# Vector-engine schedule at the end of a batch: residual, LayerNorm statistics and expert choice inside the attention loop

A Trainium2 kernel in raw Bass, reviewed for correctness before it was run.

## The reference

~~~python
import numpy as np
import jax
import jax.numpy as jnp
def _softmax(x, axis=-1):
    return jax.nn.softmax(x, axis=axis)
def _gelu(x):
    return jax.nn.gelu(x, approximate=True)
def _silu(x):
    return jax.nn.silu(x)
def _sigmoid(x):
    return jax.nn.sigmoid(x)
def _layernorm(x, axis=-1, eps=1e-05):
    m = jnp.mean(x, axis=axis, keepdims=True)
    v = jnp.var(x, axis=axis, keepdims=True)
    return (x - m) / jnp.sqrt(v + eps)
def _scatter_add(tgt, idx, src, axis=0):
    return tgt.at[idx].add(src)
def _segment_sum(src, seg, n):
    return jax.ops.segment_sum(src, seg, n)
kernel_name = 'mk_seq_postln_d1_jaxref_r8_7190a7'
def setup_inputs(seed: int=0):
    np.random.seed(seed)
    _w = jnp.asarray
    def _L0_attn_setup():
        import jax, jax.numpy as jnp
        import numpy as np
        B, T, C, H = (2, 256, 128, 16)
        R = 32
        LORA_SCALE = 0.5
        HD = C // H
        def lora_linear(x, w, b, la, lb):
            return x @ w.T + b + LORA_SCALE * (x @ la.T @ lb.T)
        key = jax.random.key(seed)
        ks = jax.random.split(key, 8)
        std = 0.02
        return {'x': jax.random.normal(ks[0], (B, T, C), jnp.float32), 'w_attn': jax.random.normal(ks[1], (3 * C, C), jnp.float32) * std, 'b_attn': jnp.zeros((3 * C,), jnp.float32), 'la_attn': jax.random.normal(ks[2], (R, C), jnp.float32) * std, 'lb_attn': jax.random.normal(ks[3], (3 * C, R), jnp.float32) * std, 'w_proj': jax.random.normal(ks[4], (C, C), jnp.float32) * std, 'b_proj': jnp.zeros((C,), jnp.float32), 'la_proj': jax.random.normal(ks[5], (R, C), jnp.float32) * std, 'lb_proj': jax.random.normal(ks[6], (C, R), jnp.float32) * std}
    _L0_attn_in = _L0_attn_setup()
    def _L0_ffn_setup():
        import jax, jax.numpy as jnp
        import numpy as np
        NUM_EXPERTS = 8
        TOP_K = 2
        B, T, D, F = (4, 256, 128, 352)
        key = jax.random.key(seed)
        ks = jax.random.split(key, 5)
        return {'x': jax.random.normal(ks[0], (B, T, D), dtype=jnp.float32), 'router_w': jax.random.normal(ks[1], (D, NUM_EXPERTS), dtype=jnp.float32) * 0.02, 'gate_proj': jax.random.normal(ks[2], (NUM_EXPERTS, D, F), dtype=jnp.float32) * 0.02, 'up_proj': jax.random.normal(ks[3], (NUM_EXPERTS, D, F), dtype=jnp.float32) * 0.02, 'down_proj': jax.random.normal(ks[4], (NUM_EXPERTS, F, D), dtype=jnp.float32) * 0.02}
    _L0_ffn_in = _L0_ffn_setup()
    _d = {'L0_attn_x': _L0_attn_in['x'], 'L0_attn_w_attn': _L0_attn_in['w_attn'], 'L0_attn_b_attn': _L0_attn_in['b_attn'], 'L0_attn_la_attn': _L0_attn_in['la_attn'], 'L0_attn_lb_attn': _L0_attn_in['lb_attn'], 'L0_attn_w_proj': _L0_attn_in['w_proj'], 'L0_attn_b_proj': _L0_attn_in['b_proj'], 'L0_attn_la_proj': _L0_attn_in['la_proj'], 'L0_attn_lb_proj': _L0_attn_in['lb_proj'], 'L0_ffn_router_w': _L0_ffn_in['router_w'], 'L0_ffn_gate_proj': _L0_ffn_in['gate_proj'], 'L0_ffn_up_proj': _L0_ffn_in['up_proj'], 'L0_ffn_down_proj': _L0_ffn_in['down_proj']}
    _x0 = _d['L0_attn_x']
    _d['L0_attn_x'] = jax.random.normal(jax.random.fold_in(jax.random.key(seed), 1), (4, 512, 128), dtype=_x0.dtype)
    del _x0
    return _d
def reference(L0_attn_x, L0_attn_w_attn, L0_attn_b_attn, L0_attn_la_attn, L0_attn_lb_attn, L0_attn_w_proj, L0_attn_b_proj, L0_attn_la_proj, L0_attn_lb_proj, L0_ffn_router_w, L0_ffn_gate_proj, L0_ffn_up_proj, L0_ffn_down_proj):
    def _L0_attn_ref(x, w_attn, b_attn, la_attn, lb_attn, w_proj, b_proj, la_proj, lb_proj):
        import jax, jax.numpy as jnp
        import numpy as np
        B, T, C, H = (2, 256, 128, 16)
        R = 32
        LORA_SCALE = 0.5
        HD = C // H
        def lora_linear(x, w, b, la, lb):
            return x @ w.T + b + LORA_SCALE * (x @ la.T @ lb.T)
        Bsz, Tlen, Cdim = x.shape
        qkv = lora_linear(x, w_attn, b_attn, la_attn, lb_attn)
        q, k, v = jnp.split(qkv, 3, axis=2)
        rs = lambda t: t.reshape(Bsz, Tlen, H, HD).transpose(0, 2, 1, 3)
        q, k, v = (rs(q), rs(k), rs(v))
        att = jnp.einsum('bhqd,bhkd->bhqk', q, k) * (1.0 / np.sqrt(HD))
        causal = jnp.tril(jnp.ones((Tlen, Tlen), dtype=bool))
        att = jnp.where(causal[None, None], att, -jnp.inf)
        att = jax.nn.softmax(att, axis=-1)
        y = jnp.einsum('bhqk,bhkd->bhqd', att, v)
        y = y.transpose(0, 2, 1, 3).reshape(Bsz, Tlen, Cdim)
        return lora_linear(y, w_proj, b_proj, la_proj, lb_proj)
    def _L0_ffn_ref(x, router_w, gate_proj, up_proj, down_proj):
        import jax, jax.numpy as jnp
        import numpy as np
        NUM_EXPERTS = 8
        TOP_K = 2
        B, T, D, F = (4, 256, 128, 352)
        scores = jnp.einsum('btd,de->bte', x, router_w).astype(jnp.float32)
        probs = jax.nn.softmax(scores, axis=-1)
        routing_weights, routing_idx = jax.lax.top_k(probs, TOP_K)
        routing_weights = (routing_weights / jnp.sum(routing_weights, axis=-1, keepdims=True)).astype(x.dtype)
        one_hot = jax.nn.one_hot(routing_idx, NUM_EXPERTS, dtype=x.dtype)
        expert_w = jnp.einsum('btke,btk->bte', one_hot, routing_weights)
        dispatched = jnp.einsum('btd,btke->bted', x, one_hot)
        gate = jnp.einsum('bted,edf->btef', dispatched, gate_proj)
        up = jnp.einsum('bted,edf->btef', dispatched, up_proj)
        acts = jax.nn.silu(gate) * up
        expert_out = jnp.einsum('btef,efd->bted', acts, down_proj)
        return jnp.einsum('bted,bte->btd', expert_out, expert_w)
    x = L0_attn_x
    x = _layernorm(x + _L0_attn_ref(x, L0_attn_w_attn, L0_attn_b_attn, L0_attn_la_attn, L0_attn_lb_attn, L0_attn_w_proj, L0_attn_b_proj, L0_attn_la_proj, L0_attn_lb_proj), axis=-1)
    x = _layernorm(x + _L0_ffn_ref(x, L0_ffn_router_w, L0_ffn_gate_proj, L0_ffn_up_proj, L0_ffn_down_proj), axis=-1)
    return x
_drawn_inputs = setup_inputs
def setup_inputs(seed=0):
    import zlib
    import numpy as np
    out = dict(_drawn_inputs(seed))
    spreads = {'L0_attn_b_attn': (0.0, 0.398), 'L0_attn_b_proj': (0.0, 0.1)}
    factors = {'L0_attn_w_attn': 8.0,
     'L0_attn_la_attn': 8.0,
     'L0_attn_lb_attn': 8.0,
     'L0_attn_la_proj': 8.0,
     'L0_attn_lb_proj': 8.0,
     'L0_ffn_router_w': 8.0,
     'L0_ffn_gate_proj': 8.0,
     'L0_ffn_up_proj': 8.0,
     'L0_ffn_down_proj': 8.0}
    for name, (base, spread) in spreads.items():
        noise = np.random.default_rng([zlib.crc32(name.encode()), seed]).standard_normal(out[name].shape)
        drawn = base * np.exp(spread * noise) if base else spread * noise
        out[name] = jnp.asarray(drawn.astype(out[name].dtype))
    for name, factor in factors.items():
        out[name] = (out[name] * factor).astype(out[name].dtype)
    return out
~~~

## The kernel before

This version passed the check below.

Parts that the change does not touch are left out, as marked.

~~~python
from contextlib import ExitStack
import concourse.bass as bass
from concourse import mybir
ALU = mybir.AluOpType
ACT = mybir.ActivationFunctionType
F32 = mybir.dt.float32
BF16 = mybir.dt.bfloat16
I32 = mybir.dt.int32
U32 = mybir.dt.uint32
AX_X = mybir.AxisListType.X
P = 128
def causal_attention_then_top2_experts(
    nc: bass.Bass,
    x: bass.AP, w_attn: bass.AP, b_attn: bass.AP, la_attn: bass.AP, lb_attn: bass.AP,
    w_proj: bass.AP, b_proj: bass.AP, la_proj: bass.AP, lb_proj: bass.AP,
    router_w: bass.AP, gate_proj: bass.AP, up_proj: bass.AP, down_proj: bass.AP,
    out: bass.AP, parts_scratch: bass.AP, rows_scratch: bass.AP, chosen_scratch: bass.AP,
):
    B, T, C = x.shape
    H = 16
    D = C // H
    LORA_R = la_attn.shape[0]
    LORA_SCALE = 0.5
    SCALE = float(D) ** -0.5
    EPS = 1e-5
    NEG = -3.0e38
    E = router_w.shape[1]
    F = gate_proj.shape[2]
    TOKENS = B * T
    NT = TOKENS // P
    TB = T // P
    HQ = 4
    QPB = H // HQ
    G = B * QPB
    PARTS = 3
    PRODUCTS = 6
    Q_SLOTS = ((0, 3, 0), (3, 2, 1), (5, 1, 2))
    K_SLOTS = ((0, 3, None), (3, 2, None), (5, 1, None))
    HALF = P // 2
    FC = [(c, min(P, F - c)) for c in range(0, F, P)]
    NFC = len(FC)
    REGION = TOKENS + 2 * P
    MAX_TILES = TOKENS // P
    ET = (2 * TOKENS + E * (P - 1)) // P
    ROW = C + 2
    NO_ROW = 1 << 20
    ONE_ONE = 0x3F803F80
    RING = 8
    OUT_RING = 4
    POOL_ADDS = (1, 2)
# ... lines 51 to 54 left out
    with ExitStack() as ctx:
        def sb(name, shape, dt=F32):
            return ctx.enter_context(nc.sbuf_tensor(name, shape, dt))
        def pb(name, shape, dt=F32):
            return ctx.enter_context(nc.psum_tensor(name, shape, dt))
        def sem(name):
            return ctx.enter_context(nc.semaphore(name))
        X = sb("X", [P, NT, C])
        WA = sb("WA", [P, 3, C])
        WP = sb("WP", [P, C])
        LB = sb("LB", [P, 4, LORA_R])
        LA = sb("LA", [LORA_R, 2, C])
        lbT = sb("lbT", [LORA_R, 4, P])
        WT = sb("WT", [P, 3, C])
        WPT = sb("WPT", [P, C])
        RW = sb("RW", [P, E])
# ... lines 71 to 81 left out
        PW = [(TB - kb) * P for kb in range(TB)]
        POFF = [HQ * sum(PW[:kb]) for kb in range(TB)]
# ... lines 84 to 89 left out
        EARLY = 8 * T
# ... lines 91 to 114 left out
        Y = reuse(TB, C)
        yT = reuse(T)
        XR = reuse(TB, C)
# ... lines 118 to 163 left out
        GUW = free[:, 0:2 * E * F].rearrange("p (e w f) -> p e w f", e=E, w=2)
        DW = free[:, 2 * E * F:2 * E * F + E * NFC * C].rearrange("p (e k c) -> p e k c", e=E, k=NFC)
# ... lines 166 to 177 left out
        pvo = pb("pvo", [P, T])
        misc = pb("misc", [P, T])
        miscb = misc[:, :].bitcast(BF16)
        lb_loaded, w_loaded, late_loaded = sem("lb_loaded"), sem("w_loaded"), sem("late_loaded")
        x_loaded = [sem(f"x_loaded{b}") for b in range(B)]
# ... lines 183 to 189 left out
        qsplit, ksplit, split_chain = sem("qsplit"), sem("ksplit"), sem("split_chain")
        parts_stored = [[sem(f"parts_stored{s}{b}") for b in range(B)] for s in range(2)]
        stacks_loaded = sem("stacks_loaded")
        scores_for_max, max_done = sem("scores_for_max"), sem("max_done")
        scores_for_exp, exp_done = sem("scores_for_exp"), sem("exp_done")
        mchain, mparts_ready = sem("mchain"), sem("mparts_ready")
        mT_full, mT_copied = sem("mT_full"), sem("mT_copied")
        maxrows = [sem("maxrows0"), sem("maxrows1")]
        selected, vst_ready = sem("selected"), sem("vst_ready")
        pv_done, pvs_copied = sem("pv_done"), sem("pvs_copied")
        yT_full, rl_ready, y_done = sem("yT_full"), sem("rl_ready"), sem("y_done")
        pool_passed, dve_passed = sem("pool_passed"), sem("dve_passed")
        xb_ready, lists_ready = sem("xb_ready"), sem("lists_ready")
        fT_full, fT_out, proj_full = sem("fT_full"), sem("fT_out"), sem("proj_full")
        dchain = sem("dchain")
        residual_added, stats_ready, veps_ready, rstd_ready = sem("residual_added"), sem("stats_ready"), sem("veps_ready"), sem("rstd_ready")
        x1_ready, x1T_full, x1T_out = sem("x1_ready"), sem("x1T_full"), sem("x1T_out")
        router_full, scores_copied, hot_ready, gap_ready, egap_ready = sem("router_full"), sem("scores_copied"), sem("hot_ready"), sem("gap_ready"), sem("egap_ready")
        prefix_full, place_ready, numbered, scattered = sem("prefix_full"), sem("place_ready"), sem("numbered"), sem("scattered")
        fills_ready, tables_ready, filled = sem("fills_ready"), sem("tables_ready"), sem("filled")
        experts_loaded = sem("experts_loaded")
        xg_loaded = [sem(f"xg_loaded{i}") for i in range(RING)]
        xgT_full, xgT_ready = sem("xgT_full"), sem("xgT_ready")
        gate_full, gu_full, silu_done, h_ready = sem("gate_full"), sem("gu_full"), sem("silu_done"), sem("h_ready")
        hT_full, hT_ready, y_full, ys_ready = sem("hT_full"), sem("hT_ready"), sem("y_full"), sem("ys_ready")
        y_scattered = [sem(f"y_scattered{i}") for i in range(RING)]
        back_loaded = [sem(f"back_loaded{i}") for i in range(B)]
        first_added, shift_ready, norm2, last_half, out_stored = sem("first_added"), sem("shift_ready"), sem("norm2"), sem("last_half"), sem("out_stored")
        S_UNITS = [(3, 0, 2), (3, 2, 2), (2, 0, 2), (2, 2, 2), (1, 0, 4), (0, 0, 4)]
        T_UNITS = [(0, 0, 2), (0, 2, 2), (1, 0, 2), (1, 2, 2), (2, 0, 4), (3, 0, 4)]
        NU = len(S_UNITS)
        MASKED_FROM = G - 2
        PV_AT = ((0, 1, 2), (0, 1, 1))
# ... lines 223 to 232 left out
        W_DMAS = 3
        LATE_DMAS = 4
        STACK_DMAS = 2 * 2 * 16
        LOOP_FROM = 8
        LOOP_ENDS = LOOP_FROM + (ET - 1 - LOOP_FROM) // RING * RING
# ... lines 238 to 247 left out
        def _(sp):
# ... lines 249 to 277 left out
            def store_maxrows(g, par):
                sp.wait_ge(mT_copied, g + 1)
                for h in range(HQ):
                    sp.dma_start(Qs[HALF * (h % 2):HALF * (h % 2) + PARTS, bass.ds(g, 1), h // 2, :],
                                 mT[PARTS * h:PARTS * (h + 1), par, :]).then_inc(maxrows[par], 16)
            for b in range(2):
# ... lines 284 to 302 left out
            for e in range(0, E, 2):
                at = sp.value_load(fill_row[0:1, e:e + 1], min_val=e * REGION, max_val=e * REGION + TOKENS)
                sp.dma_start(rows_scratch[bass.ds(at, 2 * P), :].rearrange("(p a) c -> p (a c)", a=2),
                             fill[:, :, :].rearrange("p a c -> p (a c)")).then_inc(filled, 16)
            sp.wait_ge(tables_ready, 1)
            def first_row(j):
                return sp.value_load(row_of[0:1, bass.ds(j, 1)], min_val=0, max_val=E * REGION - P)
            def load_rows(j, ring, at=None):
                if at is None:
                    at = first_row(j)
                sp.dma_start(xg[:, ring, :], rows_scratch[bass.ds(at, P), :]).then_inc(xg_loaded[ring], 16)
            first_rows = [first_row(j) for j in range(4)]
            sp.wait_ge(scattered, 16 + 2 * TB * B * 16)
# ... lines 316 to 338 left out
        def _(pool):
# ... lines 340 to 412 left out
            def inverse_deviation(b):
                wait_counted(stats_ready, b + 1)
                pool.tensor_scalar(veps[:, :], mv[:, :, 1], EPS, None, ALU.add).then_inc(veps_ready, 1)
                pool.wait_ge(veps_ready, b + 1)
                pool.tensor_tensor(rstd[:, :], veps[:, :], minus_half[:, :], ALU.pow).then_inc(rstd_ready, 1)
            def number_rows(b):
                wait_counted(scattered, 16 + 2 * TB * 16 * b)
# ... lines 420 to 422 left out
                pool.tensor_copy(rows[:, 1, :, 0:C], rows[:, 0, :, 0:C])
                pool.tensor_copy(X[:, bass.ds(b * TB, TB), :], rows[:, 0, :, 0:C]).then_inc(numbered, 1)
            def scatter_rows(b, j, t):
                if j == 0 and t == 0:
# ... lines 427 to 430 left out
            def step(g, k, end=None, chosen_before=None, scores=True):
# ... lines 432 to 437 left out
                pool.tensor_copy(vst[:, par].rearrange("p t h d -> p (t h d)"),
                                 V9[:, bass.ds(g, 1)].rearrange("p g t h d -> p (g t h d)")).then_inc(vst_ready, 1)
                for kb in range(TB):
                    if selects:
# ... lines 442 to 469 left out
            def scatter_results(j, ring):
                wait_counted(ys_ready, j + 1)
                pool.indirect_dma_start(chosen_scratch, bass.IndirectOffsetOnAxis(xg[:, ring, C:C + 1].bitcast(U32), 0),
                                        ys[:, ring % OUT_RING, :], None, bounds_check=2 * TOKENS - 1,
                                        oob_is_err=False).then_inc(y_scattered[ring], 16)
# ... lines 475 to 479 left out
            def last_deviation(b):
                pool.wait_ge(stats_ready, B + b + 1)
                pool.tensor_scalar(veps2[:, b], mv2[:, b, :, 1], EPS, None, ALU.add).then_inc(veps_ready, 1)
                pool.wait_ge(veps_ready, B + b + 1)
                pool.tensor_tensor(rstd2[:, b], veps2[:, b], minus_half[:, :], ALU.pow).then_inc(rstd_ready, 1)
            for b in POOL_ADDS:
                pool.wait_ge(back_loaded[b], 32)
                xb = X[:, b * TB:(b + 1) * TB, :].rearrange("p t c -> p (t c)")
                pool.tensor_tensor(xb, xb, back[:, b, 0].rearrange("p t c -> p (t c)"), ALU.add).then_inc(first_added, 1)
            for b in range(B):
                last_deviation(b)
        @block.scalar
        def _(act):
# ... lines 493 to 496 left out
            for b in range(B):
                act.wait_ge(xT_full, b + 1)
                if b >= 2:
                    act.wait_ge(v_full, b - 1)
                act.activation(xT[:, b % 2, :], misc[:, :], ACT.Copy).then_inc(xT_out, 1)
                for s, full, split, done in ((0, q_full, qsplit, q_out), (1, k_full, ksplit, k_out)):
                    act.wait_ge(full, b + 1)
# ... lines 504 to 518 left out
            def copy_yT(b):
                act.wait_ge(fT_full, b + 1)
                act.activation(yT[:, :], misc[:, :], ACT.Copy).then_inc(fT_out, 1)
            def copy_x1(b):
                act.wait_ge(x1T_full, b + 1)
                act.activation(x1T[:, :], misc[:, :], ACT.Copy).then_inc(x1T_out, 1)
            def copy_scores(b):
                act.wait_ge(router_full, b + 1)
                act.activation(sc[:, :, :].rearrange("p t e -> p (t e)"), misc[:, 0:TB * E], ACT.Copy).then_inc(scores_copied, 1)
            def exp_gap(b):
                act.wait_ge(gap_ready, b + 1)
# ... lines 530 to 571 left out
            for e in range(1, E, 2):
                at = act.value_load(fill_row[0:1, e:e + 1], min_val=e * REGION, max_val=e * REGION + TOKENS)
                act.dma_start(rows_scratch[bass.ds(at, 2 * P), :].rearrange("(p a) c -> p (a c)", a=2),
                              fill[:, :, :].rearrange("p a c -> p (a c)")).then_inc(filled, 16)
            def silu(s, two):
# ... lines 577 to 601 left out
                    last = act.activation(tile, tile, ACT.Identity, bias=shift2[:, b, t:t + 1], scale=rstd2[:, b, t:t + 1])
                last.then_inc(norm2, 1)
        @block.vector
        def _(dve):
            chain = [0]
            def link(instruction, carried=False):
                instruction.then_inc(dchain, 1)
                chain[0] += 1
                if loop[0] is None:
                    dve.wait_ge(dchain, chain[0])
                else:
                    dve.wait_ge(dchain, loop[0] * LINKS + chain[0])
                    if carried:
                        dve.sem_inc(dve_passed, 1)
            loop = [None]
            LINKS = 10
            dve.memset(blank_k[:, :, :].rearrange("p a t -> p (a t)").bitcast(F32), 0.0)
            dve.memset(blank_q[:, :].bitcast(F32), 0.0).then_inc(blanks_ready, 1)
            dve.wait_ge(blanks_ready, 1)
            for a in range(2):
                last = dve.memset(blank_k[HALF * a:HALF * a + PARTS, a, :], 1.0)
            last.then_inc(blanks_ready, 1)
            dve.wait_ge(blanks_ready, 2)
            def blank(b):
                for c in range(2):
                    dve.tensor_copy(Ks[:, QPB * b:QPB * (b + 1), 2 * c:2 * c + 2, :].rearrange("p g h t -> p g (h t)"),
                                    blank_k[:, :, :].rearrange("p (o a) t -> p o (a t)", o=1).broadcast_to([P, QPB, 2 * T]))
                dve.tensor_copy(Qs[:, QPB * b:QPB * (b + 1)].rearrange("p g c t -> p (g c) t"),
                                blank_q[:, :].rearrange("p (o t) -> p o t", o=1).broadcast_to([P, 2 * QPB, T])).then_inc(blanked[b], 1)
            blank(0)
            dve.memset(pvo[:, :], 0.0)
# ... lines 633 to 639 left out
            for b in range(B):
# ... lines 641 to 651 left out
                for t in range(TB):
                    last = dve.tensor_tensor(V9[:, QPB * b:QPB * (b + 1), t, :, 0:D],
                                             slot[1][:, T + t * C:T + (t + 1) * C].rearrange("p (i h d) -> p i h d", i=QPB, h=HQ),
                                             bv_rows[:, :].rearrange("p (i h d) -> p i h d", i=QPB, h=HQ), ALU.add)
                last.then_inc(v_out, 1)
                if b == 0:
# ... lines 658 to 666 left out
            def normalize(g, i):
                dve.wait_ge(yT_full, g + 1)
                v = misc[:, :].rearrange("p (t h e) -> p t h e", t=TB, h=HQ)
                dve.reciprocal(rl[:, :, :], v[:, :, :, D]).then_inc(rl_ready, 1)
                dve.wait_ge(rl_ready, g + 1)
                dve.tensor_tensor(Y[:, :, i * HQ * D:(i + 1) * HQ * D].rearrange("p t (h d) -> p t h d", h=HQ), v[:, :, :, 0:D],
                                  rl[:, :, :].rearrange("p t (h a) -> p t h a", a=1).broadcast_to([P, TB, HQ, D]),
                                  ALU.mult).then_inc(y_done, 1)
            def statistics(src, mean_variance):
                for t in range(TB):
                    last = dve.bn_stats(stats[:, t, :], src[:, t, :])
                link(last, carried=True)
                for t in range(TB):
                    last = dve.bn_aggr(mean_variance[:, t, :], stats[:, t, :])
                last.then_inc(stats_ready, 1)
            def residual(b):
                dve.wait_ge(proj_full, b + 1)
                dve.tensor_tensor(XR[:, :, :].rearrange("p t c -> p (t c)"), misc[:, :],
                                  X[:, bass.ds(b * TB, TB), :].rearrange("p t c -> p (t c)"), ALU.add).then_inc(residual_added, 1)
            def residual_statistics(b):
                dve.wait_ge(residual_added, b + 1)
                statistics(XR, mv)
            def normed(b):
                dve.wait_ge(rstd_ready, b + 1)
                dve.wait_ge(scattered, 16 + 2 * TB * 16 * b)
                for t in range(TB):
                    last = dve.tensor_scalar(rows[:, 0, t, 0:C], XR[:, t, :], mv[:, t, 0:1], rstd[:, t:t + 1],
                                             ALU.subtract, ALU.mult)
                last.then_inc(x1_ready, 1)
            def choose(b):
                dve.wait_ge(scores_copied, b + 1)
                if not isinstance(b, int):
                    dve.sem_inc(dve_passed, 1)
                for t in range(TB):
                    last = dve.max(top[:, t, :], sc[:, t, :])
                link(last, carried=True)
                for t in range(TB):
                    last = dve.max_index(topi[:, t, :], top[:, t, :], sc[:, t, :])
                dve.tensor_tensor(gap[:, :], top[:, :, 1], top[:, :, 0], ALU.subtract).then_inc(gap_ready, 1)
                link(last)
                link(dve.tensor_copy(topf[:, :, :].rearrange("p j t -> p t j"), topi[:, :, 0:2]))
                for j in range(2):
                    last = dve.tensor_tensor(hot[:, j], lanes[:, :, :],
                                             topf[:, j, :].rearrange("p (t a) -> p t a", a=1).broadcast_to([P, TB, E]), ALU.is_equal)
                link(last)
                link(dve.tensor_tensor(hots[:, :, :], hot[:, 0], hot[:, 1], ALU.add))
                with nc.allow_low_precision(reason="counts up to four are exact in bf16"):
                    dve.tensor_reduce(hot_sum[:, :], hots[:, :, :].rearrange("p t e -> p e t"), AX_X, ALU.add).then_inc(hot_ready, 1)
            def place_rows(b):
                dve.wait_ge(egap_ready, b + 1)
                link(dve.tensor_scalar(gap[:, :], egap[:, :], 1.0, None, ALU.add))
                link(dve.reciprocal(gap[:, :], gap[:, :]))
                dve.tensor_copy(rows[:, 0, :, C + 1], gap[:, :])
                dve.tensor_tensor(rows[:, 1, :, C + 1], gap[:, :], egap[:, :], ALU.mult)
                dve.wait_ge(prefix_full, b + 1)
                for j in range(2):
                    last = dve.tensor_tensor(ranks[:, j], hot[:, j], misc[:, 0:TB * E].rearrange("p (t e) -> p t e", e=E), ALU.mult)
                link(last)
                if isinstance(b, int):
                    dve.tensor_copy(count[:, :], misc[:, TB * E:TB * E + E])
                link(dve.tensor_reduce(rank[:, :, :], ranks[:, :, :, :], AX_X, ALU.add))
                dve.tensor_tensor(carry[:, :], carry[:, :], hot_sum[:, :], ALU.add)
                dve.scalar_tensor_tensor(out=place[:, :, :], in0=topf[:, :, :], scalar=float(REGION), in1=rank[:, :, :],
                                         op0=ALU.mult, op1=ALU.add).then_inc(place_ready, 1)
            def step(g, k, end=None, scores=True, pv=True):
                par = k % 2
                for u in range(NU):
                    if scores:
                        row_max(g + 2, par, u, (2 * u) % 3)
                    if end is not None and k == 3:
                        if u == 0:
                            residual_statistics(end)
                        if u == 1:
                            normed(end)
                        if u == 4:
                            choose(end)
                    if u == (2 if k == 2 and end is not None else 4) and pv:
                        normalize(g - 1, (k + 1) % 4)
                    if end is not None and k == 2 and u == 5:
                        residual(end)
                    if end is not None and k == 3 and u == 5:
                        place_rows(end)
            for g in range(2):
                for u in range(NU):
                    row_max(g, g, u, (NU * g + u) % 3)
            step(0, 2, pv=False)
            for s in range(2):
                dve.wait_ge(parts_stored[s][B - 1], 16 * PARTS)
            step(1, 3)
            dve.wait_ge(xb_ready, 1)
            dve.wait_ge(lists_ready, 1)
            with dve.Fori(0, B - 1) as b:
                loop[0] = b
                chain[0] = 0
                for k in range(4):
                    step(4 * b + 2 + k, k, end=b)
                assert chain[0] == LINKS, chain[0]
            loop[0] = None
            chain[0] = LINKS * (B - 1)
            step(14, 0, scores=False)
            step(15, 1, scores=False)
            normalize(15, 3)
            residual(B - 1)
            residual_statistics(B - 1)
            normed(B - 1)
            choose(B - 1)
            place_rows(B - 1)
            link(dve.tensor_tensor(fill_f[:, :], count[:, :], region_f[:, :], ALU.add))
            dve.tensor_copy(fill_row[:, :], fill_f[:, :]).then_inc(fills_ready, 1)
            link(dve.tensor_tensor(over[:, :, :], count[:, :].rearrange("p (e a) -> p e a", a=1).broadcast_to([P, E, MAX_TILES]),
                                   steps16[:, :, :], ALU.is_gt))
            link(dve.tensor_reduce(ntiles[:, :], over[:, :, :], AX_X, ALU.add))
            link(dve.tensor_tensor(prod8[:, :, :], lower[:, :, :], ntiles[:, :].rearrange("p (a e) -> p a e", a=1).broadcast_to([P, E, E]), ALU.mult))
            link(dve.tensor_reduce(ends[:, :], prod8[:, :, :], AX_X, ALU.add))
            link(dve.tensor_tensor(past[:, :, :], tile_no[:, :, :], ends[:, :].rearrange("p (a e) -> p a e", a=1).broadcast_to([P, ET, E]), ALU.is_ge))
            link(dve.tensor_tensor(pastn[:, :, :], past[:, :, :], ntiles[:, :].rearrange("p (a e) -> p a e", a=1).broadcast_to([P, ET, E]), ALU.mult))
            dve.tensor_reduce(expert_f[:, :], past[:, :, :], AX_X, ALU.add)
            link(dve.tensor_reduce(first_f[:, :], pastn[:, :, :], AX_X, ALU.add))
            link(dve.tensor_tensor(first_f[:, :], tile_no[:, :, 0], first_f[:, :], ALU.subtract))
            link(dve.tensor_scalar(behind[:, :], first_f[:, :], -1.0, ntiles[:, E - 1:E], ALU.mult, ALU.add))
            link(dve.tensor_tensor(behind[:, :], behind[:, :], past[:, :, E - 1], ALU.mult))
            link(dve.tensor_tensor(first_f[:, :], first_f[:, :], behind[:, :], ALU.add))
            link(dve.tensor_scalar(expert_f[:, :], expert_f[:, :], float(E - 1), None, ALU.min))
            link(dve.tensor_scalar(first_f[:, :], first_f[:, :], float(P), None, ALU.mult))
            dve.tensor_copy(expert_of[:, :], expert_f[:, :])
            dve.scalar_tensor_tensor(out=row_of[:, :], in0=expert_f[:, :], scalar=float(REGION), in1=first_f[:, :],
                                     op0=ALU.mult, op1=ALU.add).then_inc(tables_ready, 1)
            def copy_xT(j, two):
                dve.wait_ge(xgT_full, j + 1)
                if not isinstance(j, int) or j >= 2:
                    dve.wait_ge(gu_full, j - 1)
                dve.tensor_copy(xgT[:, two, :], misc[:, 0:P]).then_inc(xgT_ready, 1)
            def copy_hT(j, two):
                dve.wait_ge(hT_full, j + 1)
# ... lines 801 to 819 left out
            def shift(b):
                dve.wait_ge(rstd_ready, B + b + 1)
                dve.scalar_tensor_tensor(out=shift2[:, b], in0=mv2[:, b, :, 0], scalar=-1.0, in1=rstd2[:, b],
                                         op0=ALU.mult, op1=ALU.mult).then_inc(shift_ready, 1)
            for b in range(B):
# ... lines 825 to 827 left out
                else:
                    dve.wait_ge(back_loaded[b], 32)
                    link(dve.tensor_tensor(xb, xb, back[:, b, 0].rearrange("p t c -> p (t c)"), ALU.add))
                link(dve.tensor_tensor(xb, xb, back[:, b, 1].rearrange("p t c -> p (t c)"), ALU.add))
                statistics(X[:, b * TB:(b + 1) * TB, :], mv2[:, b])
                if b:
# ... lines 834 to 840 left out
        def _(pe):
            def transpose_x(b):
# ... lines 843 to 845 left out
                for t in range(TB):
                    last = pe.transpose(misc[:, t * P:(t + 1) * P], X[:, b * TB + t, :], identf[:, :])
                last.then_inc(xT_full, 1)
            pe.wait_ge(ident_ready, 1)
# ... lines 850 to 879 left out
            def scores_q(g, u, n):
# ... lines 881 to 883 left out
                for h in range(0, heads, per_bank):
                    pe.matmul(v[:, h:h + per_bank, qb * P:(qb + 1) * P], identb[:, :], maskb[:, 0:per_bank, :],
                              start=True, stop=False, skip_group_check=True)
                    for j in range(h, h + per_bank):
                        head = h0 + j
                        last = pe.matmul(v[:, j, :], Qs[:, bass.ds(g, 1), head // 2, qb * P:(qb + 1) * P],
                                         Ks[:, bass.ds(g, 1), head, 0:(qb + 1) * P],
                                         start=False, stop=True, skip_group_check=True)
                last.then_inc(scores_for_max, 1)
            def scores_k(g, u, n, masked):
# ... lines 894 to 900 left out
                for j in range(heads):
                    head = h0 + j
                    last = pe.matmul(v[:, j, :], Ks[:, bass.ds(g, 1), head, kb * P:(kb + 1) * P],
                                     Qs[:, bass.ds(g, 1), head // 2, kb * P:T], start=not masked, stop=True,
                                     skip_group_check=masked)
                last.then_inc(scores_for_exp, 1)
# ... lines 907 to 925 left out
            def transpose_pv(g):
                pe.wait_ge(pvs_copied, g + 1)
                for t in range(TB):
                    last = pe.transpose(misc[:, t * P:(t + 1) * P], pvs[:, t * P:(t + 1) * P], identf[:, :])
                last.then_inc(yT_full, 1)
            def transpose_y(b):
                pe.wait_ge(y_done, QPB * b + QPB)
                for t in range(TB):
                    last = pe.transpose(misc[:, t * P:(t + 1) * P], Y[:, t, :], identf[:, :])
                last.then_inc(fT_full, 1)
            def project(b):
                pe.wait_ge(fT_out, b + 1)
                for t in range(TB):
                    last = pe.matmul(misc[:, t * C:(t + 1) * C], yT[:, t * P:(t + 1) * P], WPT[:, :], start=True, stop=True)
                last.then_inc(proj_full, 1)
            def transpose_x1(b):
                pe.wait_ge(x1_ready, b + 1)
                for t in range(TB):
                    last = pe.transpose(misc[:, t * P:(t + 1) * P], rows[:, 0, t, 0:C], identf[:, :])
                last.then_inc(x1T_full, 1)
            def route(b):
                pe.wait_ge(x1T_out, b + 1)
                for t in range(TB):
                    last = pe.matmul(misc[:, t * E:(t + 1) * E], x1T[:, t * P:(t + 1) * P], RW[:, :], start=True, stop=True)
                last.then_inc(router_full, 1)
            def count_before(b):
                pe.wait_ge(hot_ready, b + 1)
                pe.matmul(misc[:, 0:TB * E], before[:, :], hots[:, :, :].rearrange("p t e -> p (t e)"), start=True, stop=False, skip_group_check=True)
                for t in range(TB - 1):
                    n = TB - 1 - t
                    pe.matmul(misc[:, (t + 1) * E:TB * E].rearrange("p (t e) -> p t e", e=E), onesb[:, :],
                              hots[:, t:t + 1, :].broadcast_to([P, n, E]), start=False, stop=False, skip_group_check=True)
                pe.matmul(misc[:, 0:TB * E].rearrange("p (t e) -> p t e", e=E), onesb[:, :],
                          carry[:, :].rearrange("p (a e) -> p a e", a=1).broadcast_to([P, TB, E]), start=False, stop=False, skip_group_check=True)
                pe.matmul(misc[:, TB * E:TB * E + E], onesb[:, :], carry[:, :], start=False, stop=False, skip_group_check=True)
                pe.matmul(misc[:, TB * E:TB * E + E], onesb[:, :], hot_sum[:, :], start=False, stop=True,
                          skip_group_check=True).then_inc(prefix_full, 1)
            def step(g, k, end=None, scores=True, exps=True, maxrows_=True):
# ... lines 964 to 967 left out
                for u in range(NU):
# ... lines 969 to 982 left out
                            pe.wait_ge(max_done, NU * G)
                            pe.wait_ge(exp_done, NU * g + u - 2)
                        scores_k(g, u, (2 * u + 1) % 3, masked=not scores)
                    if not first:
                        for kb in range(1, TB):
                            if u == PV_AT[k == 2 and last4][kb - 1]:
                                weighted_values(g - 1, 1 - par, kb)
                    if u == (1 if scores else 0) and maxrows_:
                        if static and g <= 1:
                            pe.wait_ge(mT_copied, g + 1)
                        else:
                            pe.wait_ge(y_done, g - 1)
                            if k == 0 and not scores:
                                pe.wait_ge(place_ready, B - 1)
                            if k == 3 and last4:
                                pe.wait_ge(residual_added, end + 1)
                        transpose_max(g + 1, 1 - par)
                    if u == 2 and last4 and k == 3:
                        pe.wait_ge(mT_copied, g + 2)
                        transpose_x1(end)
                    if u == 3 and last4 and k == 3:
                        route(end)
                    if u == 4 and last4 and k == 3:
                        pe.wait_ge(scores_copied, end + 1)
                        transpose_pv(g - 1)
                    if u == (2 if k == 2 and last4 else 3) and not first and not (last4 and k == 3):
                        if maxrows_:
                            pe.wait_ge(mT_copied, g + 2)
                        else:
                            pe.wait_ge(y_done, g - 1)
                        transpose_pv(g - 1)
# ... lines 1014 to 1038 left out
            step(1, 3)
            pe.wait_ge(lists_ready, 1)
            with pe.Fori(0, B - 1) as b:
                pe.wait_ge(stacks_loaded, STACK_DMAS * b + 2 * STACK_DMAS)
                for k in range(4):
                    step(4 * b + 2 + k, k, end=b)
            pe.wait_ge(mask_ready, 1)
            step(14, 0, scores=False)
            step(15, 1, scores=False, maxrows_=False)
            for kb in range(1, TB):
                weighted_values(15, 1, kb)
            pe.wait_ge(y_done, 15)
            transpose_pv(15)
            transpose_y(B - 1)
            project(B - 1)
            pe.wait_ge(residual_added, B)
            transpose_x1(B - 1)
            route(B - 1)
            pe.wait_ge(scores_copied, B)
            count_before(B - 1)
            def transpose_rows(j, ring):
                if isinstance(j, int):
                    pe.wait_ge(xg_loaded[ring], 16 * (j // RING + 1))
                else:
                    pe.wait_ge(xg_loaded[ring], 16 * ((j - ring) // RING + 1))
                if not isinstance(j, int) or j >= 1:
                    pe.wait_ge(xgT_ready, j)
                pe.transpose(misc[:, 0:P], xg[:, ring, 0:C], identf[:, :]).then_inc(xgT_full, 1)
            def gate_up(s, two, e):
                pe.wait_ge(xgT_ready, s + 1)
                if not isinstance(s, int) or s >= 2:
                    pe.wait_ge(h_ready, s - 1)
                for w, full in enumerate((gate_full, gu_full)):
                    pe.matmul(slot[two][:, w * T:w * T + F], xgT[:, two, :],
                              GUW[:, bass.ds(e, 1), w, :].rearrange("p e f -> p (e f)"), start=True, stop=True).then_inc(full, 1)
            def transpose_hidden(j, two):
                pe.wait_ge(h_ready, j + 1)
# ... lines 1076 to 1078 left out
            def down(j, two, e):
# ... lines 1080 to 1082 left out
                for k, (f0, fn) in enumerate(FC):
                    last = pe.matmul(pvo[:, 0:C], hT[0:fn, two, k, :], DW[0:fn, bass.ds(e, 1), k, :].rearrange("p e c -> p (e c)"),
                                     start=(k == 0), stop=(k == NFC - 1))
                last.then_inc(y_full, 1)
            def expert_number(j):
                return pe.value_load(expert_of[0:1, bass.ds(j, 1)], min_val=0, max_val=E - 1)
            experts = {}
            def expert_step(s, m):
# ... lines 1091 to 1113 left out
_INS = ['L0_attn_x', 'L0_attn_w_attn', 'L0_attn_b_attn', 'L0_attn_la_attn', 'L0_attn_lb_attn', 'L0_attn_w_proj',
        'L0_attn_b_proj', 'L0_attn_la_proj', 'L0_attn_lb_proj', 'L0_ffn_router_w', 'L0_ffn_gate_proj',
        'L0_ffn_up_proj', 'L0_ffn_down_proj']
_OUTS = [((4, 512, 128), 'float32')]
def kernel(**inputs):
# ... lines 1119 to 1124 left out
    for name in _INS:
        a = _np.ascontiguousarray(inputs[name])
        arrays[f"in_{name}_dram"] = a
        args.append(nc.dram_tensor(f"in_{name}_dram", a.shape, _mybir.dt.from_np(a.dtype), kind="ExternalInput").ap())
    for i, (shape, dtype) in enumerate(_OUTS):
        dt = _mybir.dt.from_np(_np.dtype(dtype))
        args.append(nc.dram_tensor(f"out_{i}_dram", shape, dt, kind="ExternalOutput").ap())
    args.append(nc.dram_tensor("parts_scratch", (4, 2, 128 * 6, 512), _mybir.dt.bfloat16).ap())
    args.append(nc.dram_tensor("rows_scratch", (8 * (2048 + 256), 130), _mybir.dt.float32).ap())
    args.append(nc.dram_tensor("chosen_scratch", (2 * 2048, 128), _mybir.dt.float32).ap())
# ... lines 1135 to 1138 left out
~~~

## The change

The change joins the residual add and the LayerNorm statistics into one step at the end of the loop trip's third step (k 2, u 5), so that GpSimd can start the inverse deviation earlier. The add becomes a link of the VectorE chain semaphore, so `residual_added` goes away and TensorE waits on `stats_ready` before it writes `misc` again. The top-2 choice moves one unit earlier, from `u == 4` to `u == 3`, to give the routing work after it more time. `LINKS` grows from 10 to 11 to count the added link.

~~~diff
--- before.py
+++ after.py
@@ -201,9 +201,9 @@
         pool_passed, dve_passed = sem("pool_passed"), sem("dve_passed")
         xb_ready, lists_ready = sem("xb_ready"), sem("lists_ready")
         fT_full, fT_out, proj_full = sem("fT_full"), sem("fT_out"), sem("proj_full")
         dchain = sem("dchain")
-        residual_added, stats_ready, veps_ready, rstd_ready = sem("residual_added"), sem("stats_ready"), sem("veps_ready"), sem("rstd_ready")
+        stats_ready, veps_ready, rstd_ready = sem("stats_ready"), sem("veps_ready"), sem("rstd_ready")
         x1_ready, x1T_full, x1T_out = sem("x1_ready"), sem("x1T_full"), sem("x1T_out")
         router_full, scores_copied, hot_ready, gap_ready, egap_ready = sem("router_full"), sem("scores_copied"), sem("hot_ready"), sem("gap_ready"), sem("egap_ready")
         prefix_full, place_ready, numbered, scattered = sem("prefix_full"), sem("place_ready"), sem("numbered"), sem("scattered")
         fills_ready, tables_ready, filled = sem("fills_ready"), sem("tables_ready"), sem("filled")
@@ -613,9 +613,9 @@
                     dve.wait_ge(dchain, loop[0] * LINKS + chain[0])
                     if carried:
                         dve.sem_inc(dve_passed, 1)
             loop = [None]
-            LINKS = 10
+            LINKS = 11
             dve.memset(blank_k[:, :, :].rearrange("p a t -> p (a t)").bitcast(F32), 0.0)
             dve.memset(blank_q[:, :].bitcast(F32), 0.0).then_inc(blanks_ready, 1)
             dve.wait_ge(blanks_ready, 1)
             for a in range(2):
@@ -680,12 +680,10 @@
                     last = dve.bn_aggr(mean_variance[:, t, :], stats[:, t, :])
                 last.then_inc(stats_ready, 1)
             def residual(b):
                 dve.wait_ge(proj_full, b + 1)
-                dve.tensor_tensor(XR[:, :, :].rearrange("p t c -> p (t c)"), misc[:, :],
-                                  X[:, bass.ds(b * TB, TB), :].rearrange("p t c -> p (t c)"), ALU.add).then_inc(residual_added, 1)
-            def residual_statistics(b):
-                dve.wait_ge(residual_added, b + 1)
+                link(dve.tensor_tensor(XR[:, :, :].rearrange("p t c -> p (t c)"), misc[:, :],
+                                       X[:, bass.ds(b * TB, TB), :].rearrange("p t c -> p (t c)"), ALU.add))
                 statistics(XR, mv)
             def normed(b):
                 dve.wait_ge(rstd_ready, b + 1)
                 dve.wait_ge(scattered, 16 + 2 * TB * 16 * b)
@@ -733,13 +731,11 @@
                 for u in range(NU):
                     if scores:
                         row_max(g + 2, par, u, (2 * u) % 3)
                     if end is not None and k == 3:
-                        if u == 0:
-                            residual_statistics(end)
                         if u == 1:
                             normed(end)
-                        if u == 4:
+                        if u == 3:
                             choose(end)
                     if u == (2 if k == 2 and end is not None else 4) and pv:
                         normalize(g - 1, (k + 1) % 4)
                     if end is not None and k == 2 and u == 5:
@@ -766,9 +762,8 @@
             step(14, 0, scores=False)
             step(15, 1, scores=False)
             normalize(15, 3)
             residual(B - 1)
-            residual_statistics(B - 1)
             normed(B - 1)
             choose(B - 1)
             place_rows(B - 1)
             link(dve.tensor_tensor(fill_f[:, :], count[:, :], region_f[:, :], ALU.add))
@@ -994,9 +989,9 @@
                             pe.wait_ge(y_done, g - 1)
                             if k == 0 and not scores:
                                 pe.wait_ge(place_ready, B - 1)
                             if k == 3 and last4:
-                                pe.wait_ge(residual_added, end + 1)
+                                pe.wait_ge(stats_ready, end + 1)
                         transpose_max(g + 1, 1 - par)
                     if u == 2 and last4 and k == 3:
                         pe.wait_ge(mT_copied, g + 2)
                         transpose_x1(end)
@@ -1050,9 +1045,9 @@
             pe.wait_ge(y_done, 15)
             transpose_pv(15)
             transpose_y(B - 1)
             project(B - 1)
-            pe.wait_ge(residual_added, B)
+            pe.wait_ge(stats_ready, B)
             transpose_x1(B - 1)
             route(B - 1)
             pe.wait_ge(scores_copied, B)
             count_before(B - 1)
~~~

## The check

The check is the build for the chip, then a run in the instruction-level simulator with its race detector on. The run must end, and the outputs must be finite and agree with the reference within bounds. The ways it can end:

A. it passes
B. a data race: two accesses to the same memory (SBUF, PSUM or DRAM) that nothing orders, a PSUM bank conflict among them
C. a semaphore race: a wait that different increments can meet, or an increment or clear that is not ordered with a wait and can change what the wait sees
D. deadlock or hang: instructions wait on each other for ever, whether the build finds the cycle, the simulator stops, or the run times out
E. NaN or inf turns up in an output or on the way
F. wrong values: finite, but they differ from the reference by more than the check allows
G. a read of memory that was never written or still holds another tile's data, or an access out of bounds
H. the build refuses the kernel: no space, an operand or instruction that the hardware rules do not allow, or a check of the builder such as low-precision accumulation
I. the chip stops the program with an error

## The review, before the run

**Chain semaphore `dchain`.** In one loop trip the links are now as follows.
- `residual` has one.
- `statistics` has one, on the last `bn_stats`.
- `choose` has five: max, max_index, topf, hot and hots.
- `place_rows` has four: the add, the reciprocal, ranks and rank.

The sum is 11. It matches `LINKS = 11` and `assert chain[0] == LINKS`. Trip b waits for `11*b + 1` up to `11*b + 11`. The tail restarts from `chain[0] = LINKS * (B - 1)` = 33, which is three trips of 11. The count of `dve_passed` stays at three per trip and in the same order.

**`XR`, `stats`, `mv`.** `residual` writes `XR`, and `link` waits for its completion before `bn_stats` reads it. `bn_stats` is linked before `bn_aggr`. The next batch rewrites these buffers after `normed` has read `XR` and `mv`. Between the two lie `x1_ready`, the routing on TensorE, and the wait on `scores_copied`. GpSimd's read of `mv` ends before `rstd_ready`, which `normed` waits for. Moving the statistics earlier crosses no reader.

**PSUM bank `misc`.** The removed semaphore protected VectorE's read of `misc` in `residual` from TensorE's `transpose_max` at k 3, u 1. TensorE now waits `stats_ready >= end + 1`. That increment sits on the last `bn_aggr`, which is issued only after VectorE has waited for the add, so it is a stronger signal. The tail uses `pe.wait_ge(stats_ready, B)` in the same way.

`stats_ready` is raised only by VectorE. It reaches 1 to 3 in the loop, 4 in the tail and 5 to 8 in the last norm. The next rise in the loop needs the next `proj_full`, which TensorE issues after its own wait. GpSimd's wait is ordered through `rstd_ready`. A second waiter on this count is harmless.

**Deadlock from the earlier statistics.** After `proj_full`, the added work waits only for VectorE's own chain. It therefore finishes before `row_max` of k 3, u 0, and TensorE's wait at u 1 can be met.

**Deadlock from `choose` at u 3.** This place deserves the least trust, because the ScalarE order and part of TensorE's step are not shown. VectorE now waits for `scores_copied` after `row_max` 3 and before `row_max` 4.
- Score slots follow q(u) at `(2*u) % 3` and k(u) at `(2*u + 1) % 3`.
- k(4) takes slot 0, last used by q(3), which is already reduced.
- q(4) takes slot 2, last used by k(2), which needs only an exp.
- The first TensorE work that needs `row_max` 4 is k(5), in slot 2 after q(4).
- TensorE issues `route(end)` at u 3 and waits `scores_copied` at u 4, before any work of u 5. The old version passed, so ScalarE must already copy the scores before exp 5.
- Even if ScalarE runs exp 4 first, that needs only `row_max` 3.

No cycle closes. `normalize` still follows `choose`, and `place_rows` still follows both, so `transpose_pv` and `count_before` keep their order on `misc`.

**Buffers of `choose`.** `top`, `topi`, `gap`, `topf`, `hot`, `hots` and `hot_sum` had their last readers in the previous trip, behind `egap_ready`, `prefix_full` and the chain. `row_max` 4 now runs between `choose` and `normalize`, and nothing shown has it share these buffers. `place_rows` still waits for `egap_ready` and `prefix_full`.

**Build.** The new chain wait stands directly before `bn_stats` with a loop-dependent value and no `dve_passed` step. The old loop had the same shape with `residual_added`, so this form was already accepted. A leftover use of `residual_added` in the parts not shown would stop the build, but all visible uses are replaced.

**Numerics and shapes.** Operands, dtypes and arithmetic are unchanged.

Chances: A 83%, B 4%, C 3%, D 5%, E 0.5%, F 1.5%, G 0.5%, H 2%, I 0.5%.

Forecast: A

## The result

The version passed the check.

## Which parts matter

Each of these was run through the same check:

- the change without its part at lines 205 to 205 (from `residual_added, stats_ready, veps_ready, rstd_ready = sem("residual_ad`) of the kernel before: passed the check

## Why

The version passed the check. The run with the declaration of `residual_added` put back also passed. That run shows that this unused semaphore did no harm in the check and that the rest of the change does not need the declaration removed. It says nothing about the ordering, which rests on the code and on the full pass.

**PSUM `misc` between the residual add and TensorE's next write.**
- VectorE reads `misc` in `residual`.
- In the loop, the next write of `misc` by TensorE that is shown is `transpose_max(g + 1, 1 - par)` at k 3, u 1. The wait in front of it is now `pe.wait_ge(stats_ready, end + 1)`.
- `link` makes VectorE wait for the add to complete before any `bn_stats`. `last.then_inc(stats_ready, 1)` sits on the last `bn_aggr`, further down the same queue. The count therefore cannot rise while the add is still reading.
- By the slot arithmetic below, k(1) at u 1 takes slot 0 after q(0), so TensorE should already need `row_max` 0 there, which VectorE issues after its wait for the add. The new wait states the order directly, but it may not be the only thing that gives it; the waits in front of `scores_k` are not shown, and the change without the new wait was not run.
- In the tail the new wait also looks redundant. `transpose_x1` waits for `x1_ready`, which comes after `normed` and so after the statistics.

**`XR` between the add and `bn_stats`.** The old code ordered the two with `dve.wait_ge(residual_added, b + 1)`. The new code uses `link`. A bare `tensor_tensor` in that place would have left a read after write on one engine with only program order. The Trainium skill's VectorE page says that the pipeline drain does not make this safe. That slip was not run.

**`dchain` counts.** One trip has 1 link in `residual`, 1 in `statistics`, 5 in `choose` and 4 in `place_rows`, so 11. Trip b waits for `11*b + 1` to `11*b + 11`, and the tail starts from 33. With `LINKS` left at 10, `assert chain[0] == LINKS, chain[0]` would have stopped the build (not run).

**`stats_ready` with two waiters.** TensorE and GpSimd both wait for the count of batch b. The next increment in the loop needs the next `proj_full`, which TensorE issues after its own wait. It also comes after VectorE's wait on `rstd_ready`, which GpSimd raises after its own wait. Neither wait can be met by a later batch's increment.

**`choose` at u 3.** In code order, TensorE issues the scores of u 3, then `route(end)`. VectorE runs `row_max` 3, then waits for `scores_copied`, then runs `row_max` 4.
- To reach `route`, TensorE needs slot 0 for q(3), which held k(1), and slot 1 for k(3), which held q(2). That takes `row_max` 2 and no later one.
- k(4) reuses slot 0 after q(3), and `row_max` 3 has run by then.
- Of this step's score tiles, only k(5), in slot 2 after q(4), needs `row_max` 4. TensorE issues it after its own wait on `scores_copied` at u 4.

The margin is limited. At u 1, VectorE would wait for scores that come after `route`, while TensorE stood before `route` at k(3), waiting for `row_max` 2. That is a deadlock by the slot arithmetic, not run.

**Not settled.** ScalarE's order around `copy_scores` is inferred from the old version passing, since TensorE already waited there before u 5. No timing was shown, so whether the change saves time is open.

## On a chip

Only the simulator was run, so behaviour under the chip's real timing is open. The Trainium skill's VectorE page names a semaphore among the remedies for a same-engine read after write, and its PSUM page asks for one on a shared PSUM bank; the code has both, on `XR` and on `misc`. No chip run is shown.

## The review in hindsight

The forecast was right. Two steps decided it. The first was that the increment on the last `bn_aggr` "is issued only after VectorE has waited for the add, so it is a stronger signal". The second was the slot table, which shows that k(5) is the first TensorE work to need `row_max` 4.

One step is left implicit. The deadlock argument for `choose` lists what TensorE does after `route(end)`; what TensorE needs to reach it is covered only by the claim that the first work to need `row_max` 4 is k(5). By the same arithmetic, k(3) takes slot 1 after q(2), so `row_max` 2 is enough, and `row_max` 3 has already run. That line would have shown how far `choose` could still move.

The sentence that the statistics finish "before `row_max` of k 3, u 0" is also loose. The last `bn_aggr` is only issued by then, because no chain wait follows it. The conclusion does not need more.

## What to carry to other kernels

When a semaphore is removed and its waiters move to a later one, check that the later increment can rise only once the access that the old one guarded is complete (here it is issued only after a wait on that completion), and that no later round's increment can meet the moved wait. On VectorE, keep a semaphore between a write and the next instruction that reads it, since program order is not enough. When a blocking wait moves earlier in an interleaved schedule, list what the other engine needs both to reach the signal and to go on to its next wait, slot by slot. If chain waits are computed per trip, recount every link in the trip.
